# A change to a kernel

A Trainium2 kernel in raw Bass. Each change is traced through the code before it is run; then its result is given, and at the end why.

## The inputs

From the reference program:

~~~python
kernel_name = 'mk_xattn_ffn_d2_seqx_r4_b95a49'
~~~

The reference program's inputs, by name, type and shape:

~~~text
x: float32 [4, 512, 512]
ctx_512: float32 [4, 512, 128]
mask_SxS2_bk1: bool [512, 512]
mask_BxS2_bf0: bool [4, 512]
L0_xattn_Wq: float32 [128, 128]
L0_xattn_bq: float32 [128]
L0_xattn_Wk: float32 [128, 128]
L0_xattn_bk: float32 [128]
L0_ffn_w_gate: float32 [1408, 512]
L0_ffn_w_up: float32 [1408, 512]
L0_ffn_w_down: float32 [512, 1408]
L0_ffn_up_reorder_index: int32 [512]
L0_ffn_down_reorder_index: int32 [1408]
L1_xattn_Wq: float32 [2048, 512]
L1_xattn_w_kc_q: float32 [16, 128, 384]
L1_xattn_w_kc_kv: float32 [16, 128, 128]
L1_xattn_W_qr: float32 [16, 384, 64]
L1_xattn_W_kr: float32 [16, 128, 64]
L1_xattn_Wo: float32 [512, 2048]
L1_ffn_Wr: float32 [32, 512]
L1_ffn_U: float32 [32, 512, 16]
L1_ffn_V: float32 [32, 16, 512]
L1_ffn_attr: float32 [32, 32]
L1_ffn_Wa: float32 [1, 32]
~~~

## The kernel

This version passes the check below. Parts that the changes do not touch are left out, as marked.

~~~python
from contextlib import ExitStack
import numpy as np
import concourse.bass as bass
from concourse import mybir
P = 128
B, S, D = 4, 512, 512
T = B * S
NT = T // P
TPB = S // P
KC = D // P
DC = 128
FF = 1408
FC = FF // P
H = 16
HP = H // 2
R = 64
CQ = 384
QC = CQ // P
NP_ = B * HP
HALF = R
LN_EPS = 1e-5
# ... lines 22 to 35 left out
def ring(ctx, nc):
    def sb(name, shape, dt=F32):
        return ctx.enter_context(nc.sbuf_tensor(name, shape, dt))
    def ps(name, shape, dt=F32):
        return ctx.enter_context(nc.psum_tensor(name, shape, dt))
    def sem(name):
        return ctx.enter_context(nc.semaphore(name))
    return sb, ps, sem
# ... lines 44 to 49 left out
def after(eng, sem, value):
    if not isinstance(value, int) or value > 0:
        eng.wait_ge(sem, value)
# ... lines 53 to 58 left out
        sb, ps, _ = ring(ctx, nc)
# ... lines 60 to 67 left out
        stats = sb("a_stats", [P, NT, 6])
        mv = sb("a_mv", [P, NT, 2])
        var_eps = sb("a_vareps", [P, NT])
        m_half = sb("a_mhalf", [P, NT])
        qT = sb("a_qT", [P, S])
        kT = sb("a_kT", [P, B, S])
        neg_mean = sb("a_negmean", [P, NT])
        shift = sb("a_shift", [P, NT])
        unread = sb("a_unread", [P, D], BF16)
        xn = sb("a_xn", [P, 2, S])
        z = sb("a_z", [P, 2, S])
        prob = sb("a_prob", [P, 2, S])
# ... lines 80 to 83 left out
        ps_k = ps("a_psk", [P, 2, S])
        ps_s = ps("a_pss", [P, 2, S])
        ps_bias = ps("a_psbias", [P, 2, S])
        x_loaded = [sem(f"a_x_loaded{b}") for b in range(B)]
        w_loaded = sem("a_w_loaded")
        m_loaded = sem("a_m_loaded")
        halves = sem("a_halves")
        stats_done = sem("a_stats_done")
        rstd_done = sem("a_rstd_done")
# ... lines 93 to 104 left out
        x_done = sem("a_x_done")
# ... lines 106 to 110 left out
        block = ctx.enter_context(nc.Block())
        @block.sync
        def _(sp):
            sp.dma_start(wT[:, 0, :], d["L0_WqT"]).then_inc(w_loaded, 16)
            sp.dma_start(wT[:, 1, :], d["L0_WkT"]).then_inc(w_loaded, 16)
            sp.dma_start(bias_qk[:, 0:1], d["L0_xattn_bq"].rearrange("(p o) -> p o", o=1)).then_inc(w_loaded, 16)
            sp.dma_start(bias_qk[:, 1:2], d["L0_xattn_bk"].rearrange("(p o) -> p o", o=1)).then_inc(w_loaded, 16)
            sp.dma_start(ctxT[:], d["ctxT"]).then_inc(w_loaded, 16)
            x_rows = d["x"].rearrange("(n p) c -> p n c", p=P)
            for b in range(B):
                sp.dma_start(x_res[:, TPB * b:TPB * (b + 1), :], x_rows[:, TPB * b:TPB * (b + 1), :]).then_inc(x_loaded[b], 16)
                if b == 0:
                    sp.dma_start(mask8[:], d["attn_mask"].rearrange("(t p) l -> p t l", p=P)).then_inc(m_loaded, 16)
                    sp.dma_start(pad8[:], d["pad_mask"].rearrange("(o b) l -> o b l", o=1).broadcast_to([P, B, S])).then_inc(m_loaded, 16)
            sp.dma_start(w_in["idx"][:], d["down_idx"].rearrange("(c p) -> p c", p=P), allow_slow_non_contiguous=True).then_inc(w_in["idx_loaded"], 16)
            sp.dma_start(w_in["raw_d"][:], d["L0_ffn_w_down"].rearrange("(c p) k -> p c k", p=P)).then_inc(w_in["down_loaded"], 16)
            clear_stale(sp)
# ... lines 128 to 144 left out
                pool.tensor_scalar(tok["neg_mean"][:, tiles], tok["sum"][:, tiles], -1.0 / D, 0.0, ALU.mult, ALU.add).then_inc(tok_means, 1)
# ... lines 146 to 265 left out
SLOTS = 4
SCALES_SLOT = (2 * FC + 9) % SLOTS
def stage_quantize(nc, sem, clear_stale, d, scr, x_res, rstd, tok, w_guT, w_dT, scale_rows, ident_b, qT, out_scale, w_in):
    N = 2 * FC
    with ExitStack() as ctx:
        sb, ps, _ = ring(ctx, nc)
# ... lines 272 to 280 left out
        neg_mean, tok_sq = tok["neg_mean"], tok["sq"]
        unread = sb("w_unread", [P, D], BF16)
        var_eps = sb("w_vareps", [P, NT])
        m_half = sb("w_mhalf", [P, NT])
# ... lines 285 to 287 left out
        ps_t = ps("w_pst", [P, SLOTS, 1024], BF16)
# ... lines 289 to 299 left out
        halves = sem("w_halves")
        squared = sem("w_squared")
        var_done = sem("w_var_done")
        rstd_done = sem("w_rstd_done")
# ... lines 304 to 308 left out
        rows_loaded = sem("w_rows_loaded")
# ... lines 310 to 334 left out
        TOPS = ((0, 2), (2, 7), (7, 14), (14, N))
# ... lines 336 to 366 left out
        block = ctx.enter_context(nc.Block())
# ... lines 368 to 410 left out
        def _(pool):
            pool.memset(m_half[:], -0.5).then_inc(halves, 1)
            pool.memset(identf[:], 0.0).then_inc(ids, 1)
            pool.memset(ident_b[:], 0.0).then_inc(ids, 1)
            pool.wait_ge(ids, 2)
            for m in (identf, ident_b):
                pool.affine_select(out=m[:], in_=m[:], compare_op=ALU.not_equal, fill=1.0, base=0,
                                   pattern=[[-1, P]], channel_multiplier=1).then_inc(ids, 1)
            for n in range(NT):
                pool.wait_ge(scaled, n + 1)
                pool.tensor_scalar(raw[:, n, :], x_res[:, n, :], neg_mean[:, n:n + 1], 1.0, ALU.add, ALU.mult).then_inc(centred, 1)
            pool.wait_ge(halves, 1)
            pool.wait_ge(var_done, 1)
            pool.tensor_tensor(rstd[:], var_eps[:], m_half[:], ALU.pow).then_inc(rstd_done, 1)
# ... lines 425 to 515 left out
        def _(dve):
# ... lines 517 to 570 left out
            for o in range(ALL + 3):
# ... lines 572 to 587 left out
                    shift_item(o)
                if 0 < o <= ALL:
                    round_item(o - 1)
# ... lines 591 to 597 stand in the diff
        up = sb("g_up", [P, 2, FF])
        big = sb("g_big", [P, 2, FF], BF16)
        hq = sb("g_hq", [P, 2, FF], BF16)
        hqT = sb("g_hqT", [P, 2, FC, P], BF16)
# ... lines 602 to 604 left out
        ps_g = ps("g_psg", [P, 3, 512])
        ps_u = ps("g_psu", [P, 3, 512])
        ps_t = ps("g_pst", [P, 1024], BF16)
# ... lines 608 to 624 left out
        x_done = sem("g_x_done")
        CH = ((0, 512), (512, 1024), (1024, FF))
        TURNS = ((0, 8), (8, FC))
# ... lines 628 to 632 left out
            return 0 <= n < NT
        block = ctx.enter_context(nc.Block())
        @block.sync
        def _(sp):
            load_next(sp)
            x_rows = x_out.rearrange("(n p) c -> p n c", p=P)
# ... lines 639 to 644 stand in the diff
            def step(n):
                if runs(n - 1):
                    m = n - 1
                    if runs(n - 3):
                        pool.wait_ge(hrounded, n - 2)
                    pool.wait_ge(silu_done, m + 1)
                    pool.wait_ge(up_out, m + 1)
                    pool.tensor_tensor(gate[:, m % 3, :], gate[:, m % 3, :], up[:, m % 2, :], ALU.mult).then_inc(prod_done, 1)
                if runs(n - 4):
                    m = n - 4
                    pool.wait_ge(y_out, m + 1)
                    pool.tensor_tensor(x_res[:, m, :], x_res[:, m, :], y[:, m % 2, :], ALU.add).then_inc(x_done, 1)
            steps(step)
# ... lines 658 to 718 left out
        def _(dve):
            def step(n):
# ... lines 721 to 741 left out
                if runs(n - 1):
# ... lines 743 to 750 left out
                    dve.tensor_scalar(htop[:, m % 3, 3:4], htop[:, m % 3, 2:3], ROUNDER, None, ALU.mult).then_inc(htops, 1)
            steps(step)
            dve.wait_ge(x_done, NT)
def weight_buffers(sb, sem):
    return {
        "idx": sb("w_idx", [P, FC], I32),
        "raw": sb("w_raw", [P, 2 * FC, D]),
        "raw_d": sb("w_rawd", [P, KC, FF]),
        "idx_loaded": sem("w_idx_loaded"),
        "gathered": sem("w_gathered"),
        "down_loaded": sem("w_down_loaded"),
    }
def scratch(nc, name, shape):
    return nc.dram_tensor(name, shape, F32).ap()
def one(a, n):
# ... lines 766 to 928 stand in the diff
        kv = sb("l_kv", [P, 2, TPB, DC], F32R)
        q_st = sb("l_qst", [P, 2, 2, S], F32R)
        k_pair = sb("l_kpair", [P, 2, S], F32R)
        k_st = sb("l_kst", [P, 2, 2, 2, S], F32R)
# ... lines 933 to 942 stand in the diff
        m_half = sb("l_mhalf", [P, 1])
        x_rstd = sb("l_xrstd", [P, 1])
        nmax = sb("l_nmax", [P, 4])
        rsum = sb("l_rsum", [P, 4])
        rinv = sb("l_rinv", [P, 4])
        ps_s = ps("l_pss", [P, 2, S])
        ps_p = ps("l_psp", [P, 2, S])
        ps_qk = ps("l_psqk", [P, S])
        ps_c = ps("l_psc", [P, 2, S])
        ps_o = ps("l_pso", [P, D])
        w_loaded = [sem(f"l_w_loaded{s}") for s in range(2)]
        xT_loaded = [sem(f"l_xT_loaded{c}") for c in range(KC)]
        kvT_loaded = sem("l_kvT_loaded")
        kv_loaded = [sem(f"l_kv_loaded{c}") for c in range(TPB)]
        pv_mm = sem("l_pv_mm")
        out_loaded = [sem(f"l_out_loaded{s}") for s in range(2)]
        x_loaded = [sem(f"l_x_loaded{s}") for s in range(2)]
        x_stats = sem("l_x_stats")
        half_made = sem("l_half_made")
        rstd_done = sem("l_rstd_done")
        x_normed = sem("l_x_normed")
        x_turned = sem("l_x_turned")
        x_hi = sem("l_x_hi")
# ... lines 966 to 971 stand in the diff
        k_mm = sem("l_k_mm")
        q_hi = sem("l_q_hi")
        q_lo = sem("l_q_lo")
# ... lines 975 to 981 left out
        normed = sem("l_normed")
# ... lines 983 to 989 left out
        def flat(a):
            letters = "bcdefg"[:len(a.shape) - 1]
            return a.rearrange(f"p {' '.join(letters)} -> p ({' '.join(letters)})").bitcast(F32)
# ... lines 993 to 1003 left out
        def lagged(n, j, lag):
            at = j - lag
            if isinstance(n, int) and n == 0 and at < 0:
                return None
            if at >= UNITS:
                return None
            return at
        def next_pair(n, j):
# ... lines 1012 to 1017 stand in the diff
            return 2 * n + j // 8, j % 8
        def turned_next(n, j):
            if j % UNITS == 8:
# ... lines 1021 to 1026 left out
        def out_step(n, j):
            at = j - OUT_LAG
# ... lines 1029 to 1034 left out
        block = ctx.enter_context(nc.Block())
        @block.sync
        def _(sp):
            def load_pair(slot, h):
                sp.dma_start(flat(a_w[:, slot]), one(scr["a"], h)).then_inc(w_loaded[slot], 16)
                sp.dma_start(flat(kr_w[:, slot]), one(scr["kr"], h)).then_inc(w_loaded[slot], 16)
            def load_values(b, c):
                sp.dma_start(kv[:, :, c, :].bitcast(F32), one(scr["kv"], b).rearrange("p (a t c) -> p a t c", a=2, t=TPB)[:, :, c, :]).then_inc(kv_loaded[c], 16)
# ... lines 1043 to 1053 left out
            def load_tokens(b):
                for c in range(KC):
                    sp.dma_start(flat(xT[:, c]), one(scr["xT"], b)[:, c * 2 * S:(c + 1) * 2 * S]).then_inc(xT_loaded[c], 16)
            xT_tiles = scr["xT"].rearrange("b p (c a t n) -> b t p c a n", c=KC, a=2, t=TPB)
            def load_next(b, t):
                if not isinstance(b, int) or b or t >= 2:
                    sp.wait_ge(x_normed, TPB * b + t - 1)
                sp.dma_start(x_raw[:, t % 2, :], one(x2, b + 1)[t]).then_inc(x_loaded[t % 2], 16)
            def store_next(b, t):
                sp.wait_ge(x_lo, TPB * b + t + 1)
                sp.dma_start(one(xT_tiles, b + 1)[t].rearrange("p c a n -> p (c a) n"), xT_next[:].rearrange("p c a n -> p (c a) n").bitcast(F32)).then_inc(x_stored, 16)
            def load_keys(b):
# ... lines 1066 to 1080 stand in the diff
                    if not (first and p == 0):
                        move_keys(g, p % 2)
                    if p == HP - 1 and not last:
                        sp.wait_ge(k_mm, HP * (b + 1))
                        load_keys(b + 1)
                    if not (last and p >= HP - 2):
                        sp.wait_ge(q_mm, g + 1)
                        load_pair(p % 2, (p + 2) % HP)
# ... lines 1089 to 1120 left out
            for t in range(TPB):
                sp.wait_ge(added, (4 * B - 1) * TPB + t + 1)
                sp.dma_start(x3[B - 1, t], acc[:, t, :]).then_inc(acc_stored[t], 16)
            for t in range(TPB):
                sp.wait_ge(acc_stored[t], 16 * B)
            clear_stale(sp)
        @block.gpsimd
        def _(pool):
            def unit(n, j):
                if j < UNITS:
                    pool.wait_ge(rinv_done, UNITS * n + j + 1)
                    pool.tensor_tensor(prob[:, j % 4, :], prob[:, j % 4, :], rinv[:, j % 4:j % 4 + 1].broadcast_to([P, S]), ALU.mult).then_inc(normed, 1)
                k, i = ahead(n, j)
                if i == 2:
# ... lines 1135 to 1141 stand in the diff
            def keys(p, slot):
                after(pe, q_lo, 2 * p)
                pe.wait_ge(w_loaded[slot], 32 * (p // 2 + 1))
                pe.wait_ge(kvT_loaded, 16 * (p // HP + 1))
                for m, (x, y) in enumerate(((0, 0), (0, 1), (1, 0))):
                    ins = pe.matmul(ps_qk[:], kr_w[:, slot, x, :], kvT[:, y, :], start=(m == 0), stop=(m == 2))
                ins.then_inc(k_mm, 1)
            def queries(p, slot, c):
                if c == 0:
                    pe.wait_ge(k_lo, p + 1)
                pe.wait_ge(xT_loaded[c], 16 * (p // HP + 1))
                for m, (x, y) in enumerate(((0, 0), (0, 1), (1, 0))):
                    ins = pe.matmul(ps_qk[:], a_w[:, slot, x, c, :], xT[:, c, y, :], start=(c == 0 and m == 0), stop=(c == KC - 1 and m == 2))
                if c == KC - 1:
                    ins.then_inc(q_mm, 1)
            def unit(n, j):
                u = UNITS * n + j
                if j < UNITS:
# ... lines 1160 to 1166 left out
                    for x in range(2):
                        ins = pe.matmul(ps_s[:, j % 2, :], q_st[:, pair % 2, h, t * P:(t + 1) * P], k_st[:, pair % 2, h, x, :],
# ... lines 1169 to 1189 left out
                if (at := out_step(n, j)) is not None:
# ... lines 1191 to 1198 left out
                    for k, x, y in products[4 * (step - 1):4 * step] if step else ():
                        slot = (QUAD * quad + k) % HEADS
                        ins = pe.matmul(ps_o[:], cT[:, slot, x, t * P:(t + 1) * P], out_w[:, quad % 2, k, y, :], start=((k, x, y) == products[0]), stop=((k, x, y) == products[-1]))
# ... lines 1202 to 1207 left out
                if i == 6:
                    pe.wait_ge(x_normed, k + 1)
                    pe.wait_ge(q_lo, 2 * (4 * n + j // 8 + 1) + 2)
                    for c in range(KC):
                        ins = pe.transpose(ps_qk[:, c * P:(c + 1) * P], xn[:, c * P:(c + 1) * P], ident[:])
                    ins.then_inc(x_turned, 1)
                if j % 8 == 0 and next_pair(n, j) is not None and not (isinstance(n, int) and n == 0 and j == 0):
                    if (done := turned_next(n, j)) is not None:
                        pe.wait_ge(x_lo, done)
                    keys(*next_pair(n, j))
            def prepare(p, slot, i):
                if i == 2:
                    queries(p, slot, 0)
# ... lines 1221 to 1230 stand in the diff
            def keep_queries(p, slot):
                act.wait_ge(q_mm, p + 1)
                after(act, s_mm, 8 * (p - 1))
                for h in range(2):
                    rows = slice(h * R, (h + 1) * R)
                    act.activation(q_st[rows, slot, h, :], ps_qk[rows, :], ACT.Copy).then_inc(q_hi, 1)
            def keep_keys(p, slot):
                act.wait_ge(k_mm, p + 1)
                if not isinstance(p, int) or p >= 1:
                    act.wait_ge(k_moved[1 - slot], 64 * ((p - 1) // 2 + 1))
                act.activation(k_pair[:, 0, :], ps_qk[:], ACT.Copy).then_inc(k_hi, 1)
            def prepare(p, slot, i):
                if i == 1:
                    keep_keys(p, slot)
                if i == 4:
                    keep_queries(p, slot)
            def unit(n, j):
                u = UNITS * n + j
                if (at := lagged(n, j, TURN_LAG)) is not None:
                    act.wait_ge(turned, u - TURN_LAG + 1)
                    g = HEADS * n + at // 4
                    if at % 4 == 0:
                        after(act, pv_mm, TPB * (g - 1))
                    act.activation(pT[:, (at // 4) % 2, 0, :, (at % 4) * P:(at % 4 + 1) * P],
                                   ps_p[:, at % 2, :].rearrange("p (c n) -> p c n", n=P), ACT.Copy).then_inc(pT_hi, 1)
                if j < UNITS:
                    act.wait_ge(max_done, u + 1)
                    after(act, turned, u - 3)
                    act.activation(prob[:, j % 4, :], ps_s[:, j % 2, :], ACT.Exp, bias=nmax[:, j % 4:j % 4 + 1],
                                   accum_out=rsum[:, j % 4:j % 4 + 1]).then_inc(exp_done, 1)
# ... lines 1261 to 1266 stand in the diff
                    prepare(np[0], np[1], j % 8)
                k, i = ahead(n, j)
                if i == 7:
# ... lines 1270 to 1277 stand in the diff
            def keep_queries(p, slot):
                for h in range(2):
                    rows, other = slice(h * R, (h + 1) * R), slice((1 - h) * R, (2 - h) * R)
                    dve.wait_ge(q_hi, 2 * p + h + 1)
                    dve.tensor_tensor(q_st[other, slot, h, :], ps_qk[rows, :], q_st[rows, slot, h, :].bitcast(F32), ALU.subtract).then_inc(q_lo, 1)
            def keep_keys(p):
                dve.wait_ge(k_hi, p + 1)
                dve.tensor_tensor(k_pair[:, 1, :], ps_qk[:], k_pair[:, 0, :].bitcast(F32), ALU.subtract).then_inc(k_lo, 1)
            def prepare(p, slot, i):
                if i == 1:
                    keep_keys(p)
                if i == 4:
                    keep_queries(p, slot)
# ... lines 1291 to 1293 left out
            def unit(n, j):
# ... lines 1295 to 1311 left out
                if j % 4 == 3 and (at := out_step(n, j - 1)) is not None:
# ... lines 1313 to 1316 left out
                    dve.wait_ge(added, TPB * q_index + t) if not isinstance(n, int) or n or quad or t else None
                    dve.tensor_tensor(acc[:, t, :], ps_o[:], acc[:, t, :], ALU.add).then_inc(added, 1)
                if (np := next_pair(n, j)) is not None:
                    prepare(np[0], np[1], j % 8)
                if i == 1:
                    dve.wait_ge(x_loaded[j // 8], 16 * (n + 1))
                    dve.bn_stats(stats[:], x_raw[:, j // 8, :]).then_inc(x_stats, 1)
                    past(dve, x_stats, 3 * k + 1, ticks)
                    dve.bn_aggr(mv[:], stats[:]).then_inc(x_stats, 1)
                    dve.wait_ge(x_stats, 3 * k + 2)
                    dve.tensor_scalar(var_eps[:], mv[:, 1:2], LN_EPS, None, ALU.add).then_inc(x_stats, 1)
                if i == 7:
                    dve.wait_ge(x_hi, k + 1)
                    dve.tensor_tensor(xT_next[:, :, 1, :], ps_qk[:].rearrange("p (c n) -> p c n", n=P), xT_next[:, :, 0, :].bitcast(F32), ALU.subtract).then_inc(x_lo, 1)
                if i == 3:
# ... lines 1332 to 1340 stand in the diff
TOP = 2
def stage_routed_experts(nc, sem, clear_stale, d, x_in, out, ident):
    with ExitStack() as ctx:
        sb, ps, _ = ring(ctx, nc)
# ... lines 1345 to 1356 left out
        xn = sb("e_xn", [P, D])
        stats = sb("e_stats", [P, 2, 6])
        mv = sb("e_mv", [P, 2, 2])
        var_eps = sb("e_vareps", [P, 2])
        rstd = sb("e_rstd", [P, 2])
        xT = sb("e_xT", [P, 2, KC, 2, P], F32R)
# ... lines 1363 to 1373 left out
        ps_t = ps("e_pst", [P, 2, D])
        ps_s = ps("e_pss", [P, 2, D])
        ps_h = ps("e_psh", [P, 2, E * RE])
        ps_v = ps("e_psv", [P, 2, D])
        w_loaded = [sem(f"e_w_loaded{i}") for i in range(3)]
        a_loaded = sem("e_a_loaded")
        x_loaded = [sem(f"e_x_loaded{b}") for b in range(B)]
# ... lines 1381 to 1385 left out
        stats_done = sem("e_stats_done")
        rstd_done = sem("e_rstd_done")
        normed = sem("e_normed")
        x_turned = sem("e_x_turned")
# ... lines 1390 to 1415 left out
        block = ctx.enter_context(nc.Block())
# ... lines 1417 to 1440 left out
        def _(pool):
            pool.iota(order[:], pattern=[[1, E]], base=0, channel_multiplier=0, allow_small_or_imprecise_dtypes=True).then_inc(setup, 1)
            pool.memset(eps[:], -0.5).then_inc(setup, 1)
            pool.wait_ge(setup, 2)
            def invert_std(n, s):
                pool.wait_ge(stats_done, 3 * (n + 1))
                pool.tensor_tensor(rstd[:, s:s + 1], var_eps[:, s:s + 1], eps[:, 0:1], ALU.pow).then_inc(rstd_done, 1)
            for n in range(2):
                invert_std(n, n)
            def step(n, s):
                if runs(n, 2):
                    invert_std(n + 2, s)
            steps(pool, step)
# ... lines 1454 to 1642 left out
    sin, cos = np.repeat(np.sin(angle), 2, axis=-1), np.repeat(np.cos(angle), 2, axis=-1)
# ... lines 1644 to 1654 left out
class Stages:
# ... lines 1656 to 1658 left out
    def sem(self, name):
        self.shared.append(self.lasting.enter_context(self.nc.semaphore(name)))
        return self.shared[-1]
    def run(self, build, *args):
        before, stale = self.held, self.used
        self.held, self.used = ExitStack(), []
        def sem(name):
            self.used.append(self.held.enter_context(self.nc.semaphore(name)))
            return self.used[-1]
        build(self.nc, sem, lambda sp: clear(sp, stale), *args)
        before.close()
# ... lines 1670 to 1672 left out
            def _(sp):
                clear(sp, self.used + self.shared)
        self.held.close()
        self.lasting.close()
def program(nc, d, out):
    stages = Stages(nc)
    with ExitStack() as ctx:
        sb, _, _ = ring(ctx, nc)
        ident = sb("ident", [P, P])
        scr = {
            "x2": scratch(nc, "s_x2", [T, D]),
            "x3": scratch(nc, "s_x3", [T, D]),
            "kv": scratch(nc, "s_kv", [B, P, 2 * TPB * DC]),
            "kvT": scratch(nc, "s_kvT", [B, P, 2 * S]),
            "a": scratch(nc, "s_a", [HP, P, 2 * KC * P]),
            "kr": scratch(nc, "s_kr", [HP, P, 2 * P]),
# ... lines 1689 to 1720 stand in the diff
    def rows_by_chunks(a):
        return a.reshape(H, QC, P, -1).transpose(0, 2, 1, 3).reshape(H, P, -1)
    parts = {
# ... lines 1724 to 1734 left out
def kernel(**inputs):
# ... lines 1736 to 1740 left out
    cos, sin = latent_tables()
# ... lines 1742 to 1772 left out
~~~

## The check

Each version is built for the chip and then run in the instruction-level simulator with its race detector on. The run must end, and the outputs must be finite and agree with the reference within bounds. A version can fail by a data race, a semaphore race, a deadlock, NaN or inf, wrong values, a read of memory that it has not written, or a refusal by the build. The simulator fills memory that was never written with NaN and refuses most reads of bytes that still belong to an earlier tile. The race detector takes semaphore waits and drains, with what follows from them, as order. Queue order serves between TensorE's matmuls and transposes, except in the row-tile case below; on another engine it does not order a compute instruction's write after an earlier compute instruction's read, whatever the distance. It also counts as data races, when nothing orders them, two engines on one PSUM bank and 32-partition quadrant, reads included; two matmuls from different row tiles of one tiling mode into one bank and quadrant; and two Pool instructions in which different Q7 cores both read or both write the same 16 partitions, the cores being counted from each operand's start partition. A wait on an engine's compute instruction covers its earlier compute instructions. Most reads of SBUF or PSUM bytes last written under another tensor's name are refused, padding included.

## Change 1, to the kernel above

~~~diff
--- before.py
+++ after.py
@@ -591,7 +591,7 @@
                 heads(o)
             dve.wait_ge(tok_scales, 4)
             dve.wait_ge(rounded, ALL)
-def stage_quantized_gated(nc, sem, clear_stale, d, x_res, w_guT, w_dT, scale_rows, ident_b, qT, out_scale, x_out, x_stored, load_next):
+def stage_quantized_gated(nc, sem, clear_stale, d, x_res, w_guT, w_dT, scale_rows, ident_b, qT, out_scale, x_out, x_stored, load_next, hand_over):
     with ExitStack() as ctx:
         sb, ps, _ = ring(ctx, nc)
         gate = sb("g_gate", [P, 3, FF])
@@ -639,6 +639,8 @@
             for b in range(B):
                 sp.wait_ge(x_done, TPB * (b + 1))
                 sp.dma_start(x_rows[:, TPB * b:TPB * (b + 1), :], x_res[:, TPB * b:TPB * (b + 1), :]).then_inc(x_stored, 16)
+                if b == 0:
+                    hand_over(sp)
             clear_stale(sp)
         @block.gpsimd
         def _(pool):
@@ -766,163 +768,37 @@
     names = "bcdefg"[:len(a.shape) - 1]
     spaced = " ".join(names)
     return a[bass.ds(n, 1)].rearrange(f"a {spaced} -> (a {names[0]}) {spaced[2:]}") if not isinstance(n, int) else a[n]
-def head_buffers(sb, sem):
+def latent_buffers(sb, sem):
     return {
-        "kv": sb("p_kv", [P, NT, DC]),
-        "cos": sb("p_cos", [P, TPB, DC]),
-        "sin": sb("p_sin", [P, TPB, DC]),
-        "kv_loaded": sem("p_kv_loaded"),
-        "x_stored": sem("p_x_stored"),
+        "kv_rows": sb("l_kvrows", [P, NT, DC]),
+        "cos": sb("l_cos", [P, TPB, DC]),
+        "sin": sb("l_sin", [P, TPB, DC]),
+        "kr_raw": sb("l_krraw", [P, HP, P]),
+        "a_w": sb("l_aw", [P, 2, 2, KC, P], F32R),
+        "acc": sb("l_acc", [P, TPB, D]),
+        "rows_loaded": sem("l_rows_loaded"),
+        "kr_loaded": sem("l_kr_loaded"),
+        "a_loaded": sem("l_a_loaded"),
+        "x_loaded": sem("l_first_x_loaded"),
+        "x_stored": sem("l_x2_stored"),
     }
-def load_heads(sp, d, h_in):
-    sp.dma_start(h_in["kv"][:], d["ctx"].rearrange("(n p) c -> p n c", p=P)).then_inc(h_in["kv_loaded"], 16)
-    sp.dma_start(h_in["cos"][:], d["rope_cos"].rearrange("(n p) c -> p n c", p=P)).then_inc(h_in["kv_loaded"], 16)
-    sp.dma_start(h_in["sin"][:], d["rope_sin"].rearrange("(n p) c -> p n c", p=P)).then_inc(h_in["kv_loaded"], 16)
-def stage_prepare(nc, sem, clear_stale, d, scr, x_res, mean, rstd, ident, h_in):
-    with ExitStack() as ctx:
-        sb, ps, _ = ring(ctx, nc)
-        kv, cos, sin, kv_loaded = h_in["kv"], h_in["cos"], h_in["sin"], h_in["kv_loaded"]
-        rot = sb("p_rot", [P, TPB, DC])
-        kvs = sb("p_kvs", [P, 2, 2, TPB, DC], F32R)
-        kvTs = sb("p_kvTs", [P, 2, 2, S], F32R)
-        kr_raw = sb("p_krraw", [P, HP, P])
-        kr = sb("p_kr", [P, HP, 2, P], F32R)
-        xn = sb("p_xn", [P, 2, D])
-        xT = sb("p_xT", [P, 4, KC, 2, P], F32R)
-        stats = sb("p_stats", [P, NT, 6])
-        mv = sb("p_mv", [P, NT, 2])
-        var_eps = sb("p_vareps", [P, NT])
-        m_half = sb("p_mhalf", [P, NT])
-        ps_t = ps("p_pst", [P, 2, 512])
-        ps_k = ps("p_psk", [P, 2, 512])
-        rope_done = sem("p_rope_done")
-        kv_hi = sem("p_kv_hi")
-        kv_lo = sem("p_kv_lo")
-        kv_turned = sem("p_kv_turned")
-        kvT_hi = sem("p_kvT_hi")
-        kvT_lo = sem("p_kvT_lo")
-        kv_stored = [sem(f"p_kv_stored{s}") for s in range(2)]
-        kvT_stored = [sem(f"p_kvT_stored{s}") for s in range(2)]
-        kr_loaded = sem("p_kr_loaded")
-        kr_hi = sem("p_kr_hi")
-        kr_lo = sem("p_kr_lo")
-        kr_stored = sem("p_kr_stored")
-        halves = sem("p_halves")
-        stats_done = sem("p_stats_done")
-        rstd_done = sem("p_rstd_done")
-        normed = sem("p_normed")
-        x_turned = sem("p_x_turned")
-        x_hi = sem("p_x_hi")
-        x_lo = sem("p_x_lo")
-        xT_stored = sem("p_xT_stored")
-        block = ctx.enter_context(nc.Block())
-        @block.sync
-        def _(sp):
-            xT_dram = scr["xT"].rearrange("b p (c a t n) -> b t p c a n", c=KC, a=2, t=TPB)
-            sp.dma_start(kr_raw[:], d["kr_pairs"].rearrange("h p n -> p h n")).then_inc(kr_loaded, 16)
-            for n in range(TPB):
-                sp.wait_ge(x_lo, n + 1)
-                sp.dma_start(xT_dram[0][n].rearrange("p c a n -> p (c a) n"),
-                             xT[:, n].rearrange("p c a n -> p (c a) n").bitcast(F32)).then_inc(xT_stored, 16)
-                if n == 1:
-                    sp.wait_ge(kr_lo, 1)
-                    sp.dma_start(scr["kr"].rearrange("h p n -> p h n"), kr[:].rearrange("p h a n -> p h (a n)").bitcast(F32)).then_inc(kr_stored, 16)
-            for b in range(B):
-                sp.wait_ge(kv_lo, b + 1)
-                sp.dma_start(scr["kv"][b], kvs[:, b % 2].rearrange("p a t c -> p (a t c)").bitcast(F32)).then_inc(kv_stored[b % 2], 16)
-                sp.wait_ge(kvT_lo, b + 1)
-                sp.dma_start(scr["kvT"][b], kvTs[:, b % 2].rearrange("p a l -> p (a l)").bitcast(F32)).then_inc(kvT_stored[b % 2], 16)
-            clear_stale(sp)
-            sp.wait_ge(h_in["x_stored"], 16 * B)
-            sp.wait_ge(kr_stored, 16)
-            sp.wait_ge(xT_stored, 16 * TPB)
-            for s in range(2):
-                sp.wait_ge(kv_stored[s], 16 * B // 2)
-                sp.wait_ge(kvT_stored[s], 16 * B // 2)
-        @block.gpsimd
-        def _(pool):
-            pool.memset(m_half[:], -0.5).then_inc(halves, 1)
-            pool.wait_ge(halves, 1)
-            pool.wait_ge(stats_done, 2 * TPB + 2)
-            pool.tensor_tensor(rstd[:, :TPB], var_eps[:, :TPB], m_half[:, :TPB], ALU.pow).then_inc(rstd_done, 1)
-            pool.wait_ge(kv_loaded, 48)
-            for b in range(B):
-                rows = kv[:, TPB * b:TPB * (b + 1), :]
-                after(pool, rope_done, 4 * b)
-                pool.tensor_tensor(rot[:, :, :DC // 2], rows[:, :, DC // 2:], sin[:, :, :DC // 2], ALU.mult).then_inc(rope_done, 1)
-                pool.tensor_tensor(rot[:, :, DC // 2:], rows[:, :, :DC // 2], sin[:, :, DC // 2:], ALU.mult).then_inc(rope_done, 1)
-                pool.wait_ge(rope_done, 4 * b + 2)
-                pool.tensor_tensor(rows, rows, cos[:], ALU.mult).then_inc(rope_done, 1)
-                pool.wait_ge(rope_done, 4 * b + 3)
-                pool.tensor_tensor(rows, rows, rot[:], ALU.add).then_inc(rope_done, 1)
-        @block.tensor
-        def _(pe):
-            for n in range(TPB):
-                pe.wait_ge(normed, n + 1)
-                after(pe, x_lo, n - 1)
-                for c in range(KC):
-                    ins = pe.transpose(ps_t[:, n % 2, c * P:(c + 1) * P], xn[:, n % 2, c * P:(c + 1) * P], ident[:])
-                ins.then_inc(x_turned, 1)
-            for b in range(B):
-                pe.wait_ge(rope_done, 4 * b + 4)
-                after(pe, kvT_lo, b - 1)
-                for t in range(TPB):
-                    ins = pe.transpose(ps_k[:, b % 2, t * P:(t + 1) * P], kv[:, TPB * b + t, :], ident[:])
-                ins.then_inc(kv_turned, 1)
-        @block.scalar
-        def _(act):
-            for n in range(TPB):
-                act.wait_ge(x_turned, n + 1)
-                act.activation(xT[:, n, :, 0, :], ps_t[:, n % 2, :].rearrange("p (c n) -> p c n", n=P), ACT.Copy).then_inc(x_hi, 1)
-                if n == 0:
-                    act.wait_ge(kr_loaded, 16)
-                    act.activation(kr[:, :, 0, :], kr_raw[:], ACT.Copy).then_inc(kr_hi, 1)
-            for b in range(B):
-                s = b % 2
-                act.wait_ge(rope_done, 4 * b + 4)
-                after(act, kv_stored[s], 16 * (b // 2))
-                act.activation(kvs[:, s, 0], kv[:, TPB * b:TPB * (b + 1), :], ACT.Copy).then_inc(kv_hi, 1)
-                act.wait_ge(kv_turned, b + 1)
-                after(act, kvT_stored[s], 16 * (b // 2))
-                act.activation(kvTs[:, s, 0, :], ps_k[:, s, :], ACT.Copy).then_inc(kvT_hi, 1)
-        @block.vector
-        def _(dve):
-            for n in range(TPB):
-                dve.bn_stats(stats[:, n, :], x_res[:, n, :]).then_inc(stats_done, 1)
-            for n in range(TPB):
-                dve.wait_ge(stats_done, n + 1)
-                dve.bn_aggr(mv[:, n, :], stats[:, n, :]).then_inc(stats_done, 1)
-            dve.wait_ge(stats_done, 2 * TPB)
-            dve.tensor_scalar(var_eps[:, :TPB], mv[:, :TPB, 1], LN_EPS, None, ALU.add).then_inc(stats_done, 1)
-            dve.tensor_copy(mean[:, :TPB], mv[:, :TPB, 0]).then_inc(stats_done, 1)
-            dve.wait_ge(rstd_done, 1)
-            dve.wait_ge(stats_done, 2 * TPB + 2)
-            for n in range(TPB + 1):
-                if n < TPB:
-                    after(dve, x_turned, n - 1)
-                    dve.tensor_scalar(xn[:, n % 2, :], x_res[:, n, :], mean[:, n:n + 1], rstd[:, n:n + 1], ALU.subtract, ALU.mult).then_inc(normed, 1)
-                if n >= 1:
-                    m = n - 1
-                    dve.wait_ge(x_hi, m + 1)
-                    dve.tensor_tensor(xT[:, m, :, 1, :], ps_t[:, m % 2, :].rearrange("p (c n) -> p c n", n=P),
-                                      xT[:, m, :, 0, :].bitcast(F32), ALU.subtract).then_inc(x_lo, 1)
-                if n == 1:
-                    dve.wait_ge(kr_hi, 1)
-                    dve.tensor_tensor(kr[:, :, 1, :], kr_raw[:], kr[:, :, 0, :].bitcast(F32), ALU.subtract).then_inc(kr_lo, 1)
-            for b in range(B):
-                s = b % 2
-                dve.wait_ge(kv_hi, b + 1)
-                dve.tensor_tensor(kvs[:, s, 1], kv[:, TPB * b:TPB * (b + 1), :], kvs[:, s, 0].bitcast(F32), ALU.subtract).then_inc(kv_lo, 1)
-                dve.wait_ge(kvT_hi, b + 1)
-                dve.tensor_tensor(kvTs[:, s, 1, :], ps_k[:, s, :], kvTs[:, s, 0, :].bitcast(F32), ALU.subtract).then_inc(kvT_lo, 1)
-def stage_latent_attention(nc, sem, clear_stale, d, scr, x_out, ident):
+def load_latent(sp, d, scr, l_in):
+    sp.dma_start(l_in["kv_rows"][:], d["ctx"].rearrange("(n p) c -> p n c", p=P)).then_inc(l_in["rows_loaded"], 16)
+    sp.dma_start(l_in["cos"][:], d["rope_cos"].rearrange("(n p) c -> p n c", p=P)).then_inc(l_in["rows_loaded"], 16)
+    sp.dma_start(l_in["sin"][:], d["rope_sin"].rearrange("(n p) c -> p n c", p=P)).then_inc(l_in["rows_loaded"], 16)
+    sp.dma_start(l_in["kr_raw"][:], d["kr_pairs"].rearrange("h p n -> p h n")).then_inc(l_in["kr_loaded"], 16)
+    for h in range(2):
+        sp.dma_start(l_in["a_w"][:, h].rearrange("p a c n -> p (a c n)").bitcast(F32), scr["a"][h]).then_inc(l_in["a_loaded"], 16)
+def stage_latent_attention(nc, sem, clear_stale, d, scr, x_out, ident, l_in):
     UNITS, HEADS, ITERS = 32, 8, B * H // 8
     TURN_LAG, PV_LAG, OUT_LAG = 2, 6, 23
     QUAD = 4
     with ExitStack() as ctx:
         sb, ps, _ = ring(ctx, nc)
         out_w = sb("l_outw", [P, 2, QUAD, 2, D], F32R)
-        a_w = sb("l_aw", [P, 2, 2, KC, P], F32R)
+        a_w, acc, kv_rows, kr_raw = l_in["a_w"], l_in["acc"], l_in["kv_rows"], l_in["kr_raw"]
+        cos, sin = l_in["cos"], l_in["sin"]
+        rot = sb("l_rot", [P, TPB, DC])
         kr_w = sb("l_krw", [P, 2, 2, P], F32R)
         xT = sb("l_xT", [P, KC, 2, S], F32R)
         kvT = sb("l_kvT", [P, 2, S], F32R)
@@ -933,10 +809,14 @@
         prob = sb("l_prob", [P, 4, S])
         pT = sb("l_pT", [P, 2, 2, TPB, S], F32R)
         cT = sb("l_cT", [P, HEADS, 2, S], F32R)
-        acc = sb("l_acc", [P, TPB, D])
         x_raw = sb("l_xraw", [P, 2, D])
         xn = sb("l_xn", [P, D])
         xT_next = sb("l_xTnext", [P, KC, 2, P], F32R)
+        first_stats = sb("l_firststats", [P, TPB, 6])
+        first_mv = sb("l_firstmv", [P, TPB, 2])
+        first_var = sb("l_firstvar", [P, TPB])
+        first_rstd = sb("l_firstrstd", [P, TPB])
+        first_half = sb("l_firsthalf", [P, TPB])
         stats = sb("l_stats", [P, 6])
         mv = sb("l_mv", [P, 2])
         var_eps = sb("l_vareps", [P, 1])
@@ -966,6 +846,23 @@
         x_lo = sem("l_x_lo")
         x_stored = sem("l_x_stored")
         ticks = sem("l_ticks")
+        rope_done = sem("l_rope_done")
+        kr_hi = sem("l_kr_hi")
+        kr_lo = sem("l_kr_lo")
+        kr_stored = sem("l_kr_stored")
+        rows_hi = sem("l_rows_hi")
+        rows_lo = sem("l_rows_lo")
+        rows_turned = sem("l_rows_turned")
+        cols_hi = sem("l_cols_hi")
+        cols_lo = sem("l_cols_lo")
+        rows_stored = sem("l_rows_stored")
+        cols_stored = sem("l_cols_stored")
+        first_stats_done = sem("l_first_stats_done")
+        first_rstd_done = sem("l_first_rstd_done")
+        first_normed = sem("l_first_normed")
+        first_turned = sem("l_first_turned")
+        first_hi = sem("l_first_hi")
+        first_lo = sem("l_first_lo")
         acc_loaded = [sem(f"l_acc_loaded{t}") for t in range(TPB)]
         acc_stored = [sem(f"l_acc_stored{t}") for t in range(TPB)]
         q_mm = sem("l_q_mm")
@@ -1012,6 +909,12 @@
             if j >= UNITS or (isinstance(n, int) and n == ITERS - 1 and j >= UNITS - 8):
                 return None
             return n * 4 + j // 8 + 1, (j // 8 + 1) % 2
+        kr_parts = cT[:, 6:8].rearrange("p h a n -> p (h a n)").rearrange("p (h a n) -> p h a n", h=HP, a=2)
+        first_banks = [ps_s[:, 0, :], ps_s[:, 1, :], ps_p[:, 0, :], ps_p[:, 1, :]]
+        def rows_parts(b, part):
+            return kv[:, part] if b == 0 else cT[:, b - 1, part, :].rearrange("p (t c) -> p t c", t=TPB)
+        def cols_parts(b, part):
+            return kvT[:, part, :] if b == 0 else cT[:, 2 + b, part, :]
         def ahead(n, j):
             if j >= 2 * 8 or (isinstance(n, int) and n >= ITERS - 2):
                 return None, None
@@ -1066,15 +969,25 @@
                 sp.dma_start(flat(kvT), one(scr["kvT"], b)).then_inc(kvT_loaded, 16)
             x2 = scr["x2"].rearrange("(b t p) c -> b t p c", b=B, p=P)
             x3 = x_out.rearrange("(b t p) c -> b t p c", b=B, p=P)
-            load_keys(0)
-            load_pair(0, 0)
-            load_tokens(0)
-            load_pair(1, 1)
+            sp.sem_inc(kvT_loaded, 16)
+            for s in range(2):
+                sp.sem_inc(w_loaded[s], 32)
+            for c in range(TPB):
+                sp.sem_inc(kv_loaded[c], 16)
+                sp.sem_inc(acc_loaded[c], 16)
+            for c in range(KC):
+                sp.sem_inc(xT_loaded[c], 16)
             move_keys(0, 0)
-            for c in range(TPB):
-                load_values(0, c)
-            for t in range(TPB):
-                sp.dma_start(acc[:, t, :], x2[0, t]).then_inc(acc_loaded[t], 16)
+            sp.wait_ge(kr_lo, 2)
+            sp.dma_start(scr["kr"].rearrange("h p n -> p h n"), kr_parts.rearrange("p h a n -> p h (a n)").bitcast(F32)).then_inc(kr_stored, 16)
+            for b in range(1, B):
+                sp.wait_ge(rows_lo, b + 1)
+                sp.dma_start(scr["kv"][b], flat(cT[:, b - 1])).then_inc(rows_stored, 16)
+                sp.wait_ge(cols_lo, b + 1)
+                sp.dma_start(scr["kvT"][b], flat(cT[:, 2 + b])).then_inc(cols_stored, 16)
+            sp.wait_ge(kr_stored, 16)
+            sp.wait_ge(rows_stored, 16 * (B - 1))
+            sp.wait_ge(cols_stored, 16 * (B - 1))
             def batch(b, first=False, last=False):
                 for p in range(HP):
                     g = HP * b + p
@@ -1135,7 +1048,21 @@
                     pool.wait_ge(x_stats, 3 * k + 3)
                     pool.tensor_tensor(x_rstd[:], var_eps[:], m_half[:], ALU.pow).then_inc(rstd_done, 1)
             pool.memset(m_half[:], -0.5).then_inc(half_made, 1)
-            pool.wait_ge(half_made, 1)
+            pool.memset(first_half[:], -0.5).then_inc(half_made, 1)
+            pool.wait_ge(half_made, 2)
+            pool.wait_ge(l_in["rows_loaded"], 48)
+            for b in range(B):
+                rows = kv_rows[:, TPB * b:TPB * (b + 1), :]
+                after(pool, rope_done, 4 * b)
+                pool.tensor_tensor(rot[:, :, :DC // 2], rows[:, :, DC // 2:], sin[:, :, :DC // 2], ALU.mult).then_inc(rope_done, 1)
+                pool.tensor_tensor(rot[:, :, DC // 2:], rows[:, :, :DC // 2], sin[:, :, DC // 2:], ALU.mult).then_inc(rope_done, 1)
+                if b == 0:
+                    pool.wait_ge(first_stats_done, 2 * TPB + 1)
+                    pool.tensor_tensor(first_rstd[:], first_var[:], first_half[:], ALU.pow).then_inc(first_rstd_done, 1)
+                pool.wait_ge(rope_done, 4 * b + 2)
+                pool.tensor_tensor(rows, rows, cos[:], ALU.mult).then_inc(rope_done, 1)
+                pool.wait_ge(rope_done, 4 * b + 3)
+                pool.tensor_tensor(rows, rows, rot[:], ALU.add).then_inc(rope_done, 1)
             iterations(pool, unit, 0)
         @block.tensor
         def _(pe):
@@ -1221,10 +1148,30 @@
                 elif i == 3:
                     for c in range(1, KC):
                         queries(p, slot, c)
+            def turn_rows(b):
+                pe.wait_ge(rope_done, 4 * b + 4)
+                after(pe, cols_lo, b - 1)
+                for t in range(TPB):
+                    ins = pe.transpose(ps_c[:, b % 2, t * P:(t + 1) * P], kv_rows[:, TPB * b + t, :], ident[:])
+                ins.then_inc(rows_turned, 1)
+            for t in range(TPB):
+                pe.wait_ge(first_normed, t + 1)
+                for c in range(KC):
+                    ins = pe.transpose(first_banks[t][:, c * P:(c + 1) * P], prob[:, t, c * P:(c + 1) * P], ident[:])
+                ins.then_inc(first_turned, 1)
+            turn_rows(0)
+            pe.wait_ge(kr_lo, 1)
+            pe.wait_ge(cols_lo, 1)
             keys(0, 0)
+            turn_rows(1)
+            pe.wait_ge(l_in["a_loaded"], 32)
+            pe.wait_ge(first_lo, TPB)
             for i in range(8):
                 prepare(0, 0, i)
             keys(1, 1)
+            for b in range(2, B):
+                turn_rows(b)
+            pe.wait_ge(rows_lo, 1)
             iterations(pe, unit, OUT_LAG)
         @block.scalar
         def _(act):
@@ -1261,6 +1208,10 @@
                 if j % 4 == 2 and (at := lagged(n, j, PV_LAG + 4)) is not None:
                     g = HEADS * n + at // 4
                     act.wait_ge(pv_mm, TPB * (g + 1))
+                    if isinstance(n, int) and n == 0 and at // 4 == 0:
+                        act.wait_ge(kr_stored, 16)
+                        act.wait_ge(rows_stored, 16 * (B - 1))
+                        act.wait_ge(cols_stored, 16 * (B - 1))
                     after(act, out_mm, TPB * (UNITS // 16 * n + at // 16))
                     act.activation(cT[:, (at // 4) % HEADS, 0, :], ps_c[:, (at // 4) % 2, :], ACT.Copy).then_inc(c_hi, 1)
                 if (np := next_pair(n, j)) is not None:
@@ -1270,8 +1221,27 @@
                     act.wait_ge(x_turned, k + 1)
                     after(act, x_stored, 16 * k)
                     act.activation(xT_next[:, :, 0, :], ps_qk[:].rearrange("p (c n) -> p c n", n=P), ACT.Copy).then_inc(x_hi, 1)
-            for i in range(8):
-                prepare(0, 0, i)
+            def split_rows(b):
+                act.wait_ge(rope_done, 4 * b + 4)
+                act.activation(rows_parts(b, 0), kv_rows[:, TPB * b:TPB * (b + 1), :], ACT.Copy).then_inc(rows_hi, 1)
+            def split_cols(b):
+                act.wait_ge(rows_turned, b + 1)
+                act.activation(cols_parts(b, 0), ps_c[:, b % 2, :], ACT.Copy).then_inc(cols_hi, 1)
+            act.wait_ge(l_in["kr_loaded"], 16)
+            act.activation(kr_w[:, :, 0, :], kr_raw[:, :2, :], ACT.Copy).then_inc(kr_hi, 1)
+            act.activation(kr_parts[:, :, 0, :], kr_raw[:], ACT.Copy).then_inc(kr_hi, 1)
+            for t in range(TPB):
+                act.wait_ge(first_turned, t + 1)
+                act.activation(xT[:, :, 0, t * P:(t + 1) * P], first_banks[t].rearrange("p (c n) -> p c n", n=P), ACT.Copy).then_inc(first_hi, 1)
+            split_cols(0)
+            split_rows(0)
+            prepare(0, 0, 1)
+            split_rows(1)
+            split_cols(1)
+            prepare(0, 0, 4)
+            for b in range(2, B):
+                split_rows(b)
+                split_cols(b)
             iterations(act, unit, PV_LAG + 5)
         @block.vector
         def _(dve):
@@ -1332,9 +1302,41 @@
                     dve.wait_ge(rstd_done, k + 1)
                     after(dve, x_turned, k)
                     dve.tensor_scalar(xn[:], x_raw[:, j // 8, :], mv[:, 0:1], x_rstd[:], ALU.subtract, ALU.mult).then_inc(x_normed, 1)
+            def split_rows(b):
+                dve.wait_ge(rows_hi, b + 1)
+                dve.tensor_tensor(rows_parts(b, 1), kv_rows[:, TPB * b:TPB * (b + 1), :], rows_parts(b, 0).bitcast(F32), ALU.subtract).then_inc(rows_lo, 1)
+            def split_cols(b):
+                dve.wait_ge(cols_hi, b + 1)
+                dve.tensor_tensor(cols_parts(b, 1), ps_c[:, b % 2, :], cols_parts(b, 0).bitcast(F32), ALU.subtract).then_inc(cols_lo, 1)
             dve.sem_inc(out_mm, TPB)
-            for i in range(8):
-                prepare(0, 0, i)
+            dve.wait_ge(l_in["x_loaded"], 16)
+            for t in range(TPB):
+                dve.bn_stats(first_stats[:, t, :], acc[:, t, :]).then_inc(first_stats_done, 1)
+            for t in range(TPB):
+                dve.wait_ge(first_stats_done, t + 1)
+                dve.bn_aggr(first_mv[:, t, :], first_stats[:, t, :]).then_inc(first_stats_done, 1)
+            dve.wait_ge(first_stats_done, 2 * TPB)
+            dve.tensor_scalar(first_var[:], first_mv[:, :, 1], LN_EPS, None, ALU.add).then_inc(first_stats_done, 1)
+            dve.wait_ge(kr_hi, 1)
+            dve.tensor_tensor(kr_w[:, :, 1, :], kr_raw[:, :2, :], kr_w[:, :, 0, :].bitcast(F32), ALU.subtract).then_inc(kr_lo, 1)
+            dve.wait_ge(first_rstd_done, 1)
+            for t in range(TPB):
+                dve.tensor_scalar(prob[:, t, :], acc[:, t, :], first_mv[:, t, 0:1], first_rstd[:, t:t + 1], ALU.subtract, ALU.mult).then_inc(first_normed, 1)
+            for t in range(TPB):
+                dve.wait_ge(first_hi, t + 1)
+                dve.tensor_tensor(xT[:, :, 1, t * P:(t + 1) * P], first_banks[t].rearrange("p (c n) -> p c n", n=P),
+                                  xT[:, :, 0, t * P:(t + 1) * P].bitcast(F32), ALU.subtract).then_inc(first_lo, 1)
+            split_cols(0)
+            split_rows(0)
+            prepare(0, 0, 1)
+            split_rows(1)
+            split_cols(1)
+            prepare(0, 0, 4)
+            dve.wait_ge(kr_hi, 2)
+            dve.tensor_tensor(kr_parts[:, :, 1, :], kr_raw[:], kr_parts[:, :, 0, :].bitcast(F32), ALU.subtract).then_inc(kr_lo, 1)
+            for b in range(2, B):
+                split_rows(b)
+                split_cols(b)
             iterations(dve, unit, OUT_LAG + 1)
 E = 32
 RE = 16
@@ -1689,32 +1691,31 @@
             "b": scratch(nc, "s_b", [H, P, 2 * D]),
             "xT": scratch(nc, "s_xT", [B, P, 2 * KC * S]),
         }
-        if True:
+        with ExitStack() as late:
             with ExitStack() as first:
-                sb1, _, _ = ring(first, nc)
-                tok = {"sum": sb1("tok_sum", [P, NT]), "neg_mean": sb1("tok_negmean", [P, NT]), "sq": sb1("tok_sq", [P, NT])}
-                x_res = sb1("x_res", [P, NT, D])
-                mean = sb1("mean", [P, NT])
-                rstd = sb1("rstd", [P, NT])
-                with ExitStack() as gated:
-                    def far(name, shape, dt=F32):
-                        return gated.enter_context(nc.sbuf_tensor(name, shape, dt, side="right"))
-                    with ExitStack() as loads:
-                        sb_in, _, _ = ring(loads, nc)
-                        w_in = weight_buffers(sb_in, stages.sem)
-                        stages.run(stage_masked_attention, d, x_res, mean, rstd, ident, tok, w_in)
-                        w_guT = far("w_guT", [P, KC, 2 * FF], BF16)
-                        w_dT = far("w_dT", [P, FC, D], BF16)
-                        scale_rows = far("scale_rows", [P, 2 * FF + D])
-                        ident_b = far("ident_b", [P, P], BF16)
-                        qT = far("tokens_qT", [P, NT, KC, P], BF16)
-                        out_scale = far("out_scale", [P, NT])
-                        stages.run(stage_quantize, d, scr, x_res, rstd, tok, w_guT, w_dT, scale_rows, ident_b, qT, out_scale, w_in)
-                    h_in = head_buffers(sb1, stages.sem)
-                    stages.run(stage_quantized_gated, d, x_res, w_guT, w_dT, scale_rows, ident_b, qT, out_scale,
-                          scr["x2"], h_in["x_stored"], lambda sp: load_heads(sp, d, h_in))
-                stages.run(stage_prepare, d, scr, x_res, mean, rstd, ident, h_in)
-            stages.run(stage_latent_attention, d, scr, scr["x3"], ident)
+                def far(name, shape, dt=F32):
+                    return first.enter_context(nc.sbuf_tensor(name, shape, dt, side="right"))
+                tok = {"sum": far("tok_sum", [P, NT]), "neg_mean": far("tok_negmean", [P, NT]), "sq": far("tok_sq", [P, NT])}
+                x_res = far("x_res", [P, NT, D])
+                mean = far("mean", [P, NT])
+                rstd = far("rstd", [P, NT])
+                with ExitStack() as loads:
+                    sb_in, _, _ = ring(loads, nc)
+                    w_in = weight_buffers(sb_in, stages.sem)
+                    stages.run(stage_masked_attention, d, x_res, mean, rstd, ident, tok, w_in)
+                    w_guT = far("w_guT", [P, KC, 2 * FF], BF16)
+                    w_dT = far("w_dT", [P, FC, D], BF16)
+                    scale_rows = far("scale_rows", [P, 2 * FF + D])
+                    ident_b = far("ident_b", [P, P], BF16)
+                    qT = far("tokens_qT", [P, NT, KC, P], BF16)
+                    out_scale = far("out_scale", [P, NT])
+                    stages.run(stage_quantize, d, scr, x_res, rstd, tok, w_guT, w_dT, scale_rows, ident_b, qT, out_scale, w_in)
+                sb_late, _, _ = ring(late, nc)
+                l_in = latent_buffers(sb_late, stages.sem)
+                stages.run(stage_quantized_gated, d, x_res, w_guT, w_dT, scale_rows, ident_b, qT, out_scale,
+                           scr["x2"], l_in["x_stored"], lambda sp: load_latent(sp, d, scr, l_in),
+                           lambda sp: sp.dma_start(l_in["acc"][:], x_res[:, :TPB, :]).then_inc(l_in["x_loaded"], 16))
+            stages.run(stage_latent_attention, d, scr, scr["x3"], ident, l_in)
         stages.run(stage_routed_experts, d, scr["x3"], out, ident)
     stages.end()
 def head_weights(inputs):
~~~

### Trace

1. The diff, hunk by hunk.
 - `stage_quantized_gated` gains `hand_over`. SP calls it after the b=0 store; it copies `x_res[:, :TPB, :]` to `acc`, with `x_loaded` +16.
 - `head_buffers`, `load_heads` and `stage_prepare` go. `latent_buffers` and `load_latent` come: `kv_rows`, `cos`, `sin`, `kr_raw`, `a_w`, `acc`, and lasting semaphores including `x_stored` (`l_x2_stored`).
 - The latent stage gets `rot`, `first_*` tensors and semaphores, `kr_parts` in cT[6:8], `first_banks` in `ps_s`/`ps_p`, and `rows_parts`/`cols_parts` in cT[0..5].
 - SP replaces the first loads with `sem_inc` and stores `kr`, `kv` and `kvT`. Pool, PE, ACT and DVE gain prologues.
 - ACT's first cT write in the unit loop waits for the three kinds of store.
 - `program` moves `x_res`, `tok`, `mean` and `rstd` to the right side, inside `first`, closed before the latent stage.

2. Space, latent stage, in bytes per partition.
 - `ident` is 512. l_in is 8192+2048+2048+4096+8192+8192 = 32768, giving 33280.
 - The stage adds out_w 32768, rot 2048, kr_w 2048, xT 16384, kvT 4096, kv 4096, q_st 8192, k_pair 4096, k_st 16384, prob 8192, pT 32768, cT 32768, x_raw 4096, xn 2048 and xT_next 4096, which is 174080.
 - The total is 207360, plus small tensors: first_stats 96, first_mv 32, three of 16, stats 24, mv 8 and some smaller ones, under 700 even with padding.
 - The Trainium skill (SBUF) gives about 208 KiB usable, 212992. It fits, with roughly 5 KB left.

3. Space, gated stage. The right side holds tok 192, x_res 32768, mean and rstd 128, w_guT 22528, w_dT 11264, scale_rows 13312, ident_b 256, qT 16384 and out_scale 64, which is 96896. The left side holds 33280 plus the printed `g_` tensors, gate 16896, up 11264 and three of 5632, with `y` and small ones left out. About 180 KB is well inside the limit.

4. PSUM in the latent stage: ps_s 2, ps_p 2, ps_qk 1, ps_c 2, ps_o 1, so 8 banks, unchanged. `first_banks` uses the four banks of ps_s and ps_p, one token tile each. PE writes bank t, then ACT reads it on `first_turned`, then DVE reads it on `first_hi >= t+1`. Before the unit loop PE waits `first_lo >= TPB`. Closed.

5. `ps_qk` in the prologue: `keys(0,0)` follows `kr_lo >= 1` and `cols_lo >= 1`. ACT's `prepare(0,0,1)` reads on `k_mm`, DVE on `k_hi`. `queries` waits `k_lo >= 1`, and `keys(1,1)` waits `q_lo >= 2`. Closed.

6. `ps_c` turns: `turn_rows(0)` uses bank 0 and `turn_rows(1)` bank 1. `turn_rows(2)` needs `cols_lo >= 1`, `turn_rows(3)` needs `cols_lo >= 2`. Could the order deadlock? ACT runs cols0, rows0, keys0, rows1, cols1, queries0, then rows2, cols2. PE runs turn0, keys0, turn1, queries0, keys1, turn2, turn3. DVE follows ACT's order. `keys(1,1)` needs `q_lo` 2 from DVE's `prepare(0,0,4)`, which needs q_mm 1; PE issues that before `keys(1,1)`. No cycle.

7. DVE's `kr_lo` second increment needs `kr_hi >= 2`, set early by ACT. SP waits `kr_lo >= 2`, but `move_keys(0,0)` runs first and depends on k_lo, which comes earlier. Its body is left out. No cycle shows.

8. The `pow` on Pool waits `first_stats_done >= 9`: 4 bn_stats, 4 bn_aggr, 1 tensor_scalar make 9. It sits between rope multiplications and needs only DVE. Closed.

9. Removed waits. `stage_prepare` ended with `sp.wait_ge(h_in["x_stored"], 16 * B)`, the wait that covered gated's four stores `sp.dma_start(x_rows[...], x_res[...]).then_inc(x_stored, 16)`. Does anything replace it? The added SP lines wait on `kr_lo`, `rows_lo`, `cols_lo`, `kr_stored`, `rows_stored` and `cols_stored` only. The latent stage's bare `x_stored` is its own `sem("l_x_stored")`, for xT. Its left-out unchanged lines cannot name `l_in`, which was not a parameter before. No wait on `l_x2_stored` exists there. In gated, the loop goes straight to `clear_stale(sp)`, which clears the previous stage's list, not this shared semaphore.

10. Consequence in DRAM. `load_next(b, t)` reads `one(x2, b + 1)[t]`; for b=0 that is batch 1, tiles 0 and 1 with no wait in `load_next` itself. The writer is gated's b=1 store on the same issuing queue. The Trainium skill (DMA) says that two DMAs through the same engine are not ordered, and a read of what an earlier DMA wrote must wait for its semaphore. `x_loaded` covers the hand-over copy, not the b=1 to b=3 stores issued after it: it reads `x_res` and carries its own semaphore.

11. Consequence in SBUF. `x_res` is freed when `first` closes. On the right side it lies below tok's 192 bytes, at about 180032 to 212800, if the right side ends at 212992. In the latent stage cT spans 164352 to 197120, and x_raw, xn, xT_next and the `first_*` tensors follow. cT[6:8] starts at 188928, inside tiles 4 to 8 of `x_res`, the source of the b=1 and b=2 stores.
 - ACT writes `kr_parts[:, :, 0, :]` there after only `kr_loaded >= 16`.
 - DVE's `bn_stats(first_stats...)` at about 207360 falls in tile 13, the source of the b=3 store, after only `x_loaded >= 16`.
 Both are writes after reads by DMAs whose completion nobody awaits. A shift of the right edge by a few KiB keeps the overlap.

12. Could a stage end order them? A block's closing barrier orders engines. The old code still held an explicit wait on this semaphore after a block boundary, and latent's SP ends with waits on every `acc_stored`. The printed lines show no drain that awaits DMA completion; SP's own drain says nothing of these DMA writes landing. Not closed.

13. Secondary: `Stages.end` clears `self.used + self.shared`, and `l_x2_stored` is in shared with four increments that no wait names. This is met only at the end of the program.

14. `load_latent` reads scr["a"] at gated's start. The lines that store `a` and await it in quantize are left out. If that stage's own semaphores count the stores, gated's later clear needs them awaited; no finding rests on this.

15. Forecast: the missing wait on `l_x2_stored` leaves gated's stores of `x_res` to x2 unordered with the latent stage's first writes over the old `x_res` bytes, and later with `load_next`'s read of x2. This does not depend on values or schedule, and precedes the semaphore clear of step 13. A data race is expected; the remaining doubt is whether the stage boundary orders DMAs.

Verdict before the run: it fails with a data race (chance of passing: 9 in 100).

### Result

The version read memory that it had not written, or went out of bounds.

~~~text
RuntimeError: Attempt to read data for sbuf tensor x_res (id: 10) accessed memory that's potentially conflicting with
  - l_firststats (line 38, 
~~~

## Trying a fix

Step 11, from the missing wait of step 9: the message, cut after `l_firststats`, has a read of `x_res` meeting that new tensor's bytes. The gated stage must await all four stores, 16 * B on `x_stored`, before its block ends; there one wait covers x2 too.

~~~diff
--- before.py
+++ after.py
@@ -643,4 +643,5 @@
                     hand_over(sp)
             clear_stale(sp)
+            sp.wait_ge(x_stored, 16 * B)
         @block.gpsimd
         def _(pool):
~~~

Each of the four stores adds 16, so 64 is reached exactly, and every engine enters the latent stage after SP has seen it. The reads of `x_res`, the later reads of x2 and the final clear are then ordered. The hand-over copy keeps its own wait on DVE. The risk is a hidden race in the new prologue or in the early load of `scr["a"]`, whose stores are left out. Chance of passing: 80 in 100.

The patched version passed the check.

The pass confirms that awaiting all four stores on SP removes the refused read and brings no further fault in this check; the patched version was not run on a chip. The patch cures the fault: 4 * 16 = 64 increments are awaited before the block ends. That the other engines enter the latent stage only after this wait rests on the block's closing barrier, whose code is not printed. It gives up the overlap of the last stores with the latent stage's prologue. The rest of the change stays.

## Why change 1 failed

The deciding rule is in the stated check: most reads of SBUF or PSUM bytes last written under another tensor's name are refused. Before the change, `x_res` stayed allocated through `stage_prepare`, whose SP waited for `h_in["x_stored"]` to reach `16 * B` before `first` closed.

A chip could be harmed too: the Trainium skill (DMA) lets only the full completion count show that data landed, so x2 could receive overwritten bytes.

The trace in hindsight. Step 15 went wrong in choosing the class: "A data race is expected". Steps 9 to 11 had the cause. But the bytes pass from one tensor's name to another's, and the stated check has a sentence for that, which the trace never weighed against a data race. Step 11 calls the conflicts writes after reads without asking which check meets them first.

Step 12 left the stage boundary open; the failure shows that it did not hold the stores back.

Step 13 named the clear at the end. The patched version awaits all 64 increments on SP before it.

To carry over. When a change drops a wait on a store's semaphore and frees the source tensor for a later stage's buffers, look for another wait that puts the store's completion before the first write to those bytes. If there is none, this check may refuse the late read by tensor name instead of reporting a race.
